# Hand-over from routing to the expert loop: order of the last router tiles, slot-index PSUM bank, early control table, first-token copies on ScalarE

A Trainium2 kernel in raw Bass, reviewed for correctness before it was run.

## The reference

~~~python
import numpy as np
import jax
import jax.numpy as jnp
def _softmax(x, axis=-1):
    return jax.nn.softmax(x, axis=axis)
def _gelu(x):
    return jax.nn.gelu(x, approximate=True)
def _silu(x):
    return jax.nn.silu(x)
def _sigmoid(x):
    return jax.nn.sigmoid(x)
def _layernorm(x, axis=-1, eps=1e-05):
    m = jnp.mean(x, axis=axis, keepdims=True)
    v = jnp.var(x, axis=axis, keepdims=True)
    return (x - m) / jnp.sqrt(v + eps)
def _scatter_add(tgt, idx, src, axis=0):
    return tgt.at[idx].add(src)
def _segment_sum(src, seg, n):
    return jax.ops.segment_sum(src, seg, n)
kernel_name = 'mk_decoder_preln_d1_seqx_r2_2489bd'
def setup_inputs(seed: int=0):
    np.random.seed(seed)
    _w = jnp.asarray
    def _rec_inputs():
        import jax
        import jax.numpy as jnp
        _rk = jax.random.key(seed)
        x = 0.002226 + 0.9996 * jax.random.normal(jax.random.fold_in(_rk, 1), (8, 100, 512), jnp.float32)
        _lenS = 100 - jax.random.randint(jax.random.fold_in(_rk, 7), (8,), 0, max(1, 100 // 4) + 1, jnp.int32)
        _lenS2 = 722 - jax.random.randint(jax.random.fold_in(_rk, 8), (8,), 0, max(1, 722 // 4) + 1, jnp.int32)
        _ctx_1024P = jax.random.normal(jax.random.fold_in(_rk, 11), (8, 16, 512), jnp.float32)
        _ctx_1024c = jax.random.dirichlet(jax.random.fold_in(_rk, 511), 0.3 * jnp.ones((16,), jnp.float32), (8, 722))
        _ctx_1024t = jnp.einsum('bsk,bkd->bsd', _ctx_1024c, _ctx_1024P)
        _ctx_1024t = _ctx_1024t * jax.lax.rsqrt(jnp.mean(jnp.square(_ctx_1024t)) + 1e-12) * 0.953939
        ctx_1024 = -0.000125008 + 0.999885 * (_ctx_1024t + 0.3 * jax.random.normal(jax.random.fold_in(_rk, 611), (8, 722, 512), jnp.float32))
        return (x, ctx_1024)
    x, ctx_1024 = _rec_inputs()
    def _L0_attn_setup():
        import jax, jax.numpy as jnp
        import numpy as np
        B, T, D = (8, 2048, 512)
        def _rg_lru(x, Wi, bi, Wg, bg, Wo, bo):
            u = jnp.einsum('btd,ed->bte', x, Wi) + bi
            g = jax.nn.sigmoid(jnp.einsum('btd,ed->bte', x, Wg) + bg)
            def step(h, gu):
                g_t, u_t = gu
                h = g_t * h + (1.0 - g_t) * u_t
                return (h, h)
            h0 = jnp.zeros((x.shape[0], x.shape[2]), dtype=u.dtype)
            _, h = jax.lax.scan(step, h0, (jnp.swapaxes(g, 0, 1), jnp.swapaxes(u, 0, 1)))
            h = jnp.swapaxes(h, 0, 1)
            return jnp.einsum('btd,ed->bte', h, Wo) + bo
        key = jax.random.key(seed)
        ks = jax.random.split(key, 7)
        s = 1.0 / np.sqrt(D)
        return {'x': jax.random.normal(ks[0], (B, T, D), dtype=jnp.float32), 'Wi': jax.random.uniform(ks[1], (D, D), jnp.float32, -s, s), 'bi': jax.random.uniform(ks[2], (D,), jnp.float32, -s, s), 'Wg': jax.random.uniform(ks[3], (D, D), jnp.float32, -s, s), 'bg': jax.random.uniform(ks[4], (D,), jnp.float32, -s, s), 'Wo': jax.random.uniform(ks[5], (D, D), jnp.float32, -s, s), 'bo': jax.random.uniform(ks[6], (D,), jnp.float32, -s, s)}
    _L0_attn_all = _L0_attn_setup()
    _L0_attn_in = {k: v for k, v in _L0_attn_all.items() if k in ('Wi', 'bi', 'Wg', 'bg', 'Wo', 'bo')}
    del _L0_attn_all
    def _L0_xattn_setup():
        import jax, jax.numpy as jnp
        import numpy as np
        B, M, N, DIM, DH, H = (8, 2048, 64, 512, 128, 8)
        INNER = DH * H
        EPS = 1e-05
        def _layernorm(x, g, b):
            mu = jnp.mean(x, axis=-1, keepdims=True)
            var = jnp.var(x, axis=-1, keepdims=True)
            return (x - mu) * jax.lax.rsqrt(var + EPS) * g + b
        key = jax.random.key(seed)
        ks = jax.random.split(key, 8)
        sd = 0.02
        return {'x': jax.random.normal(ks[0], (B, M, DIM), jnp.float32), 'latents': jax.random.normal(ks[1], (B, N, DIM), jnp.float32), 'gamma_media': jnp.ones((DIM,), jnp.float32), 'beta_media': jnp.zeros((DIM,), jnp.float32), 'gamma_lat': jnp.ones((DIM,), jnp.float32), 'beta_lat': jnp.zeros((DIM,), jnp.float32), 'Wq': jax.random.normal(ks[2], (DIM, INNER), jnp.float32) * sd, 'bq': jnp.zeros((INNER,), jnp.float32), 'Wkv': jax.random.normal(ks[3], (DIM, 2 * INNER), jnp.float32) * sd, 'bkv': jnp.zeros((2 * INNER,), jnp.float32), 'Wo': jax.random.normal(ks[4], (INNER, DIM), jnp.float32) * sd, 'bo': jnp.zeros((DIM,), jnp.float32)}
    _L0_xattn_all = _L0_xattn_setup()
    _L0_xattn_in = {k: v for k, v in _L0_xattn_all.items() if k in ('gamma_media', 'beta_media', 'gamma_lat', 'beta_lat', 'Wq', 'bq', 'Wkv', 'bkv', 'Wo', 'bo')}
    del _L0_xattn_all
    def _L0_ffn_setup():
        import jax, jax.numpy as jnp
        import numpy as np
        B, S, H, FFN, E = (2, 1024, 512, 2048, 8)
        key = jax.random.key(seed)
        k0, k1, k2, k3 = jax.random.split(key, 4)
        return {'hidden_states': jax.random.normal(k0, (B, S, H), dtype=jnp.float32), 'Wr': jax.random.normal(k1, (H, E), dtype=jnp.float32) * 0.02, 'br': jnp.zeros((E,), dtype=jnp.float32), 'W1': jax.random.normal(k2, (E, H, FFN), dtype=jnp.float32) * 0.02, 'W2': jax.random.normal(k3, (E, FFN, H), dtype=jnp.float32) * 0.02}
    _L0_ffn_all = _L0_ffn_setup()
    _L0_ffn_in = {k: v for k, v in _L0_ffn_all.items() if k in ('Wr', 'br', 'W1', 'W2')}
    del _L0_ffn_all
    return {'x': x, 'ctx_1024': ctx_1024, 'L0_attn_Wi': _L0_attn_in['Wi'], 'L0_attn_bi': _L0_attn_in['bi'], 'L0_attn_Wg': _L0_attn_in['Wg'], 'L0_attn_bg': _L0_attn_in['bg'], 'L0_attn_Wo': _L0_attn_in['Wo'], 'L0_attn_bo': _L0_attn_in['bo'], 'L0_xattn_gamma_media': _L0_xattn_in['gamma_media'], 'L0_xattn_beta_media': _L0_xattn_in['beta_media'], 'L0_xattn_gamma_lat': _L0_xattn_in['gamma_lat'], 'L0_xattn_beta_lat': _L0_xattn_in['beta_lat'], 'L0_xattn_Wq': _L0_xattn_in['Wq'], 'L0_xattn_bq': _L0_xattn_in['bq'], 'L0_xattn_Wkv': _L0_xattn_in['Wkv'], 'L0_xattn_bkv': _L0_xattn_in['bkv'], 'L0_xattn_Wo': _L0_xattn_in['Wo'], 'L0_xattn_bo': _L0_xattn_in['bo'], 'L0_ffn_Wr': _L0_ffn_in['Wr'], 'L0_ffn_br': _L0_ffn_in['br'], 'L0_ffn_W1': _L0_ffn_in['W1'], 'L0_ffn_W2': _L0_ffn_in['W2']}
def reference(x, ctx_1024, L0_attn_Wi, L0_attn_bi, L0_attn_Wg, L0_attn_bg, L0_attn_Wo, L0_attn_bo, L0_xattn_gamma_media, L0_xattn_beta_media, L0_xattn_gamma_lat, L0_xattn_beta_lat, L0_xattn_Wq, L0_xattn_bq, L0_xattn_Wkv, L0_xattn_bkv, L0_xattn_Wo, L0_xattn_bo, L0_ffn_Wr, L0_ffn_br, L0_ffn_W1, L0_ffn_W2):
    import jax
    import jax.numpy as jnp
    def _L0_attn_ref(x, Wi, bi, Wg, bg, Wo, bo):
        import jax, jax.numpy as jnp
        import numpy as np
        B, T, D = (8, 2048, 512)
        def _rg_lru(x, Wi, bi, Wg, bg, Wo, bo):
            u = jnp.einsum('btd,ed->bte', x, Wi) + bi
            g = jax.nn.sigmoid(jnp.einsum('btd,ed->bte', x, Wg) + bg)
            def step(h, gu):
                g_t, u_t = gu
                h = g_t * h + (1.0 - g_t) * u_t
                return (h, h)
            h0 = jnp.zeros((x.shape[0], x.shape[2]), dtype=u.dtype)
            _, h = jax.lax.scan(step, h0, (jnp.swapaxes(g, 0, 1), jnp.swapaxes(u, 0, 1)))
            h = jnp.swapaxes(h, 0, 1)
            return jnp.einsum('btd,ed->bte', h, Wo) + bo
        return _rg_lru(x, Wi, bi, Wg, bg, Wo, bo)
    def _L0_xattn_ref(x, latents, gamma_media, beta_media, gamma_lat, beta_lat, Wq, bq, Wkv, bkv, Wo, bo):
        import jax, jax.numpy as jnp
        import numpy as np
        B, M, N, DIM, DH, H = (8, 2048, 64, 512, 128, 8)
        INNER = DH * H
        EPS = 1e-05
        def _layernorm(x, g, b):
            mu = jnp.mean(x, axis=-1, keepdims=True)
            var = jnp.var(x, axis=-1, keepdims=True)
            return (x - mu) * jax.lax.rsqrt(var + EPS) * g + b
        b = x.shape[0]
        xn = _layernorm(x, gamma_media, beta_media)
        ln = _layernorm(latents, gamma_lat, beta_lat)
        q = ln @ Wq + bq
        kv_input = jnp.concatenate([xn, ln], axis=1)
        kv = kv_input @ Wkv + bkv
        k, v = jnp.split(kv, 2, axis=-1)
        def to_heads(t):
            return t.reshape(b, t.shape[1], H, DH).transpose(0, 2, 1, 3)
        q, k, v = (to_heads(q), to_heads(k), to_heads(v))
        q = q * DH ** (-0.5)
        sim = jnp.einsum('bhid,bhjd->bhij', q, k)
        attn = jax.nn.softmax(sim, axis=-1)
        out = jnp.einsum('bhij,bhjd->bhid', attn, v)
        out = out.transpose(0, 2, 1, 3).reshape(b, -1, INNER)
        return out @ Wo + bo
    def _L0_ffn_ref(hidden_states, Wr, br, W1, W2):
        import jax, jax.numpy as jnp
        import numpy as np
        B, S, H, FFN, E = (2, 1024, 512, 2048, 8)
        b, s, h = hidden_states.shape
        x = hidden_states.reshape(-1, h)
        route = jax.nn.sigmoid(x @ Wr + br)
        max_prob = jnp.max(route, axis=1, keepdims=True)
        max_ind = jnp.argmax(route, axis=1)
        out = jnp.zeros_like(x)
        n_experts = Wr.shape[1]
        for e in range(n_experts):
            mask = (max_ind == e)[:, None].astype(x.dtype)
            y = jax.nn.gelu(x @ W1[e], approximate=False) @ W2[e]
            out = out + mask * y
        out = out * max_prob
        return out.reshape(b, s, h)
    x = x + _L0_attn_ref(_layernorm(x, axis=-1), L0_attn_Wi, L0_attn_bi, L0_attn_Wg, L0_attn_bg, L0_attn_Wo, L0_attn_bo)
    x = x + _L0_xattn_ref(ctx_1024, _layernorm(x, axis=-1), L0_xattn_gamma_media, L0_xattn_beta_media, L0_xattn_gamma_lat, L0_xattn_beta_lat, L0_xattn_Wq, L0_xattn_bq, L0_xattn_Wkv, L0_xattn_bkv, L0_xattn_Wo, L0_xattn_bo)
    x = x + _L0_ffn_ref(_layernorm(x, axis=-1), L0_ffn_Wr, L0_ffn_br, L0_ffn_W1, L0_ffn_W2)
    return x
_drawn_inputs = setup_inputs
def setup_inputs(seed=0):
    import zlib
    import numpy as np
    out = dict(_drawn_inputs(seed))
    spreads = {'L0_xattn_gamma_media': (1.0, 0.2),
     'L0_xattn_beta_media': (0.0, 0.1),
     'L0_xattn_gamma_lat': (1.0, 0.6),
     'L0_xattn_beta_lat': (0.0, 0.523),
     'L0_xattn_bq': (0.0, 0.8),
     'L0_xattn_bkv': (0.0, 0.1),
     'L0_xattn_bo': (0.0, 0.1),
     'L0_ffn_br': (0.0, 0.1)}
    factors = {'L0_attn_bg': 7.497, 'L0_xattn_Wq': 2.812, 'L0_attn_bi': 3.016}
    for name, (base, spread) in spreads.items():
        noise = np.random.default_rng([zlib.crc32(name.encode()), seed]).standard_normal(out[name].shape)
        drawn = base * np.exp(spread * noise) if base else spread * noise
        out[name] = jnp.asarray(drawn.astype(out[name].dtype))
    for name, factor in factors.items():
        out[name] = (out[name] * factor).astype(out[name].dtype)
    return out
~~~

## The kernel before

This version passed the check below.

Parts that the change does not touch are left out, as marked.

~~~python
from contextlib import ExitStack
import numpy as np
import concourse.bass as bass
from concourse import mybir
from concourse.alu_op_type import AluOpType as ALU
F32 = mybir.dt.float32
F32R = mybir.dt.float32r
I32 = mybir.dt.int32
ACT = mybir.ActivationFunctionType
AX = mybir.AxisListType.X
B, T, D = 8, 100, 512
MEDIA = 722
HEADS, DH = 8, 128
INNER = HEADS * DH
FFN, E = 2048, 8
P = 128
ND = D // P
NTOK = B * T
EPS = 1e-5
HALF = 4
HT = HALF * T
MC = -(-MEDIA // P)
KC = MC + 1
MLAST = MEDIA - (MC - 1) * P
KEYS = MEDIA + T
KPAD = KC * P
LAT0 = P - MLAST
KLAST = KEYS - (KC - 1) * P
DUP = P // 2
assert 0 < LAT0 < T and KLAST <= DUP
SH = [412, KEYS - 412]
ROWS = HEADS * T
RT = -(-ROWS // P)
RLAST = ROWS - (RT - 1) * P
GROUPS = [[0, 1], [2, 3], [4, 5, 6]]
GW = 2 * P + RLAST
TILE = 128
NOV = NTOK // TILE
NT = -(-NTOK // P)
TLAST = NTOK - (NT - 1) * P
T_A = HT // P
OVER = HT - T_A * P
NSLOT = E + NOV + 2
LAST_SLOT = E + NOV - 1
N_CA, N_CC = 10, 12
POOL_B, DVE_B = 2, 54 + MC
CLO = 32
FC = 512
NF = FFN // FC
NREC = 3 + E
DX = D + 3
# ... lines 52 to 120 left out
def build(nc, a, out):
    mem = Memory(nc)
    ctx = ExitStack()
    def sem(name):
        return ctx.enter_context(nc.semaphore(name))
    bank = [ctx.enter_context(nc.psum_tensor(f"bank{k}", [P, 512], F32)) for k in range(8)]
    def dram(name, shape, dtype=F32):
        return nc.dram_tensor(name, shape, dtype, kind="Internal").ap()
# ... lines 129 to 204 left out
    UNITS = 2 * HEADS
# ... lines 206 to 317 left out
    ovb = mem("ovb", [P, E])
    slot_of = mem("slot_of", [P, 2, E])
    ohs = mem("ohs", [P, NT, NSLOT])
    ohi = mem("ohi", [P, NT, NSLOT], F32R)
    assert mem.at <= mem.where(zf)
    s_x = [sem(f"s_xin{b}") for b in range(B)]
# ... lines 324 to 354 left out
    s_mvx, s_rsx, s_csp, s_cs, s_xtb, s_x2t, s_lp, s_lr = (sem(n) for n in (
        "s_mvx", "s_rsx", "s_csp", "s_cs", "s_xtb", "s_x2t", "s_lp", "s_lr"))
    s_lm, s_gate, s_oh, s_rk, s_ohi, s_tp, s_idx, s_ctl = (sem(n) for n in (
        "s_lm", "s_gate", "s_oh", "s_rk", "s_ohi", "s_tp", "s_idx", "s_ctl"))
    s_w = [sem(f"s_w{k}") for k in range(4)]
    s_wh, s_wl = sem("s_wh"), sem("s_wl")
    s_gat, s_gfree, s_x3g, s_xtp, s_xth, s_xtl = (sem(n) for n in (
        "s_gat", "s_gfree", "s_x3g", "s_xtp", "s_xth", "s_xtl"))
    s_hp, s_gelu, s_htp, s_hth, s_htl, s_yp, s_yo, s_out, s_yofree = (sem(n) for n in (
        "s_hp", "s_gelu", "s_htp", "s_hth", "s_htl", "s_yp", "s_yo", "s_out", "s_yofree"))
# ... lines 365 to 371 left out
            ("N+", 0), ("X+", 0), ("X+", 1), ("X+", 2), ("X+", 3), ("S+", 1), ("S+", 2), ("N+", 1), ("X+", 4), ("X+",
            5), ("PT+", 0), ("X+", 6)]
    rest = [("X", k) for k in range(4)] + [("S", 0), ("X", 4), ("N", 0), ("X", 5), ("S", 1), ("S", 2), ("N", 1),
                                           ("PT", 0), ("X", 6)]
    after_rest = [(what[:-1], k) for what, k in plan if what in ("S+", "N+", "PT+", "X+")]
    assert sorted(rest) == sorted(after_rest)
    TB0, HI0 = KC + 2, KC + ND + 2
    TB_USES = 2 * RT
    ZB_USES = 3 * ND
    last_plan = []
    splits = {("Z", (0, 1)): [("WV", 0)], ("Z", (0, 2)): [("WV", 1)], ("Z", (0, 3)): [("WV", 2)],
              ("Z", (1, 0)): [("WV", 3)],
              ("PT", 6): [("U", 0), ("U", 1)], ("Z", (2, 0)): [("U", 2), ("WO", 0)], ("Z", (2, 1)): [("WO", 1), ("U", 3)],
              ("Z", (2, 2)): [("WO", 2), ("WO", 3)]}
    for event in plan:
        if event[0][-1] != "+":
            last_plan += [event] + splits.get(event, [])
    tail = [("V", 0), ("C", 0), ("U", 4), ("V", 1), ("U", 5), ("V", 2), ("U", 6), ("V", 3), ("V", 4), ("U", 7),
            ("V", 5), ("U", 8), ("V", 6), ("U", 9), ("V", 7), ("U", 10),
            ("Y", 0), ("A", 0), ("B", 0), ("Y", 1), ("A", 1), ("B", 1), ("T", 0), ("Y", 2), ("A", 2), ("L", 0),
            ("B", 2), ("T", 1), ("V", 8), ("U", 11), ("L", 1), ("T", 2), ("V", 9), ("U", 12), ("V", 10), ("U", 13), ("L", 2),
            ("V", 11), ("U", 14), ("V", 12), ("U", 15), ("V", 13), ("V", 14), ("V", 15),
            ("H", 0), ("H", 1), ("Y", 3), ("A", 3), ("B", 3), ("H", 2), ("Y", 4), ("A", 4), ("B", 4), ("T", 3), ("H", 3),
            ("Y", 5), ("A", 5), ("L", 3), ("B", 5), ("T", 4), ("Y", 6), ("L", 4), ("T", 5), ("y", 6), ("A", 6), ("B", 6),
            ("L", 5), ("G", 0), ("T", 6), ("L", 6), ("G", 1)]
    gate_tiles = [slice(0, NT - 1), slice(NT - 1, NT)]
    rbank = [bank[4], bank[5], bank[4], bank[5], bank[4], bank[0], bank[1]]
    def logits_of(t):
        return rbank[t][0:tile_rows(t), 0:E]
    def ot_done(unit):
        return unit + 1 + (unit >= HEADS)
    HI_USES = 2 * ND + 2 * RT
    s_pair = [(bank[0], bank[1]), (bank[2], bank[3])]
    tbank, zbank = (bank[4], bank[5]), (bank[6], bank[7])
    def rings():
        return Ring(tbank, s_tread, 0), Ring(zbank, s_zread, 1)
    def batches(eng, body, chain=None, per=0):
        with eng.Fori(0, B - 1) as b:
            if chain:
                chain.enter(b, per)
            body(b, plan)
            if chain:
                chain.leave(B - 1)
        body(B - 1, last_plan)
    def steps(run, b, events):
        for what, k in events:
            if what[-1] == "+":
                run(b + 1, [(what[:-1], k)])
            else:
                run(b, [(what, k)])
    def tcols(c):
        return c * P, min(P, KEYS - c * P)
    wparts = [(0, 0), (1, 0), (0, 1), (1, 1), (2, None), (3, None), (4, None)]
    def weights_a(k, part, three, q):
        if k < 2:
# ... lines 427 to 459 left out
    NW = len(pieces)
    last_expert = E - 1
    def slots(eng, body, chain=None, per=0):
        eng.wait_ge(s_ctl, 1)
        def run(n, e, last):
            if chain:
# ... lines 466 to 469 left out
        def expert(e):
            at = (lambda r: ctl[0:1, r, e:e + 1]) if isinstance(e, int) else (lambda r: ctl[0:1, r, bass.ds(e, 1)])
            n0 = eng.value_load(at(0), min_val=0, max_val=LAST_SLOT)
            n1 = eng.value_load(at(1), min_val=0, max_val=LAST_SLOT)
# ... lines 474 to 494 left out
    with ctx:
        block = ctx.enter_context(nc.Block())
        @block.sync
        def _(sp):
# ... lines 499 to 549 left out
            sp.wait_ge(s_calm, 3)
            sp.dma_start(d_tok[NTOK:NTOK + 1, 0:D].rearrange("o (p x) -> (o p) x", p=P), zeros[:]).then_inc(s_zout, 16)
            sp.dma_start(d_tok[NTOK:NTOK + 1, D:DX], zeros[0:1, 0:DX - D]).then_inc(s_zout, 16)
            sp.wait_ge(s_ugp, 4 * ND)
            sp.dma_start(wk[:], a["WkT"].rearrange("(h p) d -> p h d", p=P)).then_inc(s_wk, 16)
# ... lines 555 to 690 left out
            sp.dma_start(d_z[B - 1][:, 0:whole], flat[:, 0:whole]).then_inc(s_zd, 16)
            for k in range(2):
                sp.wait_ge(s_zread[k], B * (ZB_USES // 2) + 1)
            load_unit(5)
            sp.dma_start(d_z[B - 1][:, whole:HEADS * ND * T], flat[:, whole:HEADS * ND * T]).then_inc(s_zd, 16)
            reload_units(range(6, 8))
            sp.wait_ge(s_zd, 16 * (B + 2))
            reload_units(range(8, 13))
            load_weights(0, 0, range(4))
            for b in range(T_A):
                finish(b)
            reload_units(range(13, 16))
            for b in range(T_A, NT):
                finish(b)
                if b < NT - 1:
                    load_weights(0, 0, range(b + 1, b + 2))
            whole = (NT - 1) * P
            sp.wait_ge(s_gate, 1)
            sp.dma_start(d_tok[0:whole, D:D + 3].rearrange("(t p) v -> p t v", p=P), rec[:, 1:NT, 0:3],
                         allow_slow_non_contiguous=True).then_inc(s_x2out[1], 16)
            sp.wait_ge(s_gate, 2)
            sp.dma_start(d_tok[whole:NTOK, D:D + 3], rec[0:TLAST, NT, 0:3]).then_inc(s_x2out[1], 16)
            sp.wait_ge(s_yd, NT)
            sp.dma_start(first_last[:], w_src(*pieces[NW - 1][:1], 0, pieces[NW - 1][1])).then_inc(s_w[(NW - 1) % 4], 16)
            with sp.Fori(0, E - 1) as e:
                load_weights(e + 1, e + 1, range(NW))
        @block.gpsimd
        def _(pool):
            ch = Chain(pool, s_pool)
            pool.memset(raw[:], 0.0).then_inc(s_rawz, 1)
            def inv_std(dst, var, n, parts, made, at, done, scale=0.0, plus=EPS):
                pool.wait_ge(made, at)
                apart()
                if scale:
                    ch.add(pool.tensor_scalar(dst, var, scale, plus, ALU.mult, ALU.add))
                else:
                    ch.add(pool.tensor_scalar(dst, var, plus, 0.0, ALU.add, ALU.add))
                ch.join()
                ch.add(pool.tensor_tensor(dst, dst, phalf[0:parts, 0:n], ALU.pow))
                ch.join()
                pool.sem_inc(done, 1)
            def apart():
                pool.sem_inc(s_apart, 1)
            def rows_std(turn):
                inv_std(rsr[:], mvr[:, :, 1], MC, P, s_mvr, turn + 1, s_rsr)
            pool.wait_ge(s_id, 48)
            for g in range(2):
                bs = slice(HALF * g, HALF * g + HALF)
                inv_std(rsa[0:T, 0, bs], mva[0:T, 0, bs, 1], HALF, T, s_mva, g + 1, s_rsa)
# ... lines 740 to 777 left out
            def gather(rows):
                apart()
                pool.indirect_dma_start(
                    out=gat[:], out_offset=None, in_=d_tok,
                    in_offset=bass.IndirectOffsetOnAxis(ap=rows, axis=0)).then_inc(s_gat, 16)
            def slot(n, e, last):
                pool.wait_ge(s_gat, n * 16 + 32)
                apart()
                ch.add(pool.tensor_copy(idc[:], idx[:, bass.ds(n, 2, 2)]))
                ch.join()
                if not (last and e is last_expert):
                    pool.wait_ge(s_gfree, n + 2)
                    gather(idc[:, 1:2])
                pool.wait_ge(s_yo, n + 2)
                apart()
                pool.indirect_dma_start(
                    out=out, out_offset=bass.IndirectOffsetOnAxis(ap=idc[:, 0:1], axis=0),
                    in_=yo[:], in_offset=None, bounds_check=NTOK - 1, oob_is_err=False).then_inc(s_out, 16)
                pool.wait_ge(s_out, n * 16 + 16)
                pool.sem_inc(s_yofree, 1)
            gather(idx0[:])
            pool.wait_ge(s_idx, 2)
            pool.wait_ge(s_gfree, 1)
            gather(idx[:, 1:2])
            last_slot = slots(pool, slot, ch, 1)
            pool.wait_ge(s_gat, last_slot * 16 + 32)
        @block.tensor
        def _(pe):
# ... lines 806 to 1050 left out
            for b in range(NT):
                if b % HALF == 0:
                    pe.wait_ge(s_ohi, b // HALF + 1)
                r = tile_rows(b)
                last = pe.matmul(bank[5][:, 0:2], ohp[0:r, b, :], tokr[0:r, b, :], start=b == 0, stop=b == NT - 1)
            last.then_inc(s_tp, 1)
            keep_running(bank[3], wsh[0][:, 0, :], 20)
            def tokens(n):
                pe.wait_ge(s_x3g, n + 1)
                for c in range(ND):
                    last = pe.transpose(bank[4][:, c * P:(c + 1) * P], x3g[:, c * P:(c + 1) * P], ident[:])
# ... lines 1062 to 1075 left out
                            [((xg_h[:, c, :], xg_l[:, c, :]), (wsh[q][:, c, :], wsl[q][:, c, :]))
                             for c in range(ND)], True, True).then_inc(s_hp, 1)
                    elif what == "H":
                        pe.wait_ge(s_gelu, n * NF + k + 1)
                        for c in range(4):
                            last = pe.transpose(bank[2 + k % 2][:, c * P:(c + 1) * P],
                                                hid[k % 2][:, c * P:(c + 1) * P], ident[:])
                        last.then_inc(s_htp, 1)
                    elif what == "O":
                        q = piece_of[(2, k)]
                        pe.wait_ge(s_htl, n * NF + k + 1)
                        pe.wait_ge(s_wl, e * NW + q + 1)
                        if k == 0:
                            pe.wait_ge(s_yo, n + 1)
                        last = split_products(
                            pe, bank[6][:],
                            [((ht_h[k % 2][:, c, :], ht_l[k % 2][:, c, :]),
                              (wsh[q][:, c, :], wsl[q][:, c, :])) for c in range(4)], k == 0, k == NF - 1)
                        last.then_inc(s_yp, 1)
            tokens(0)
            for b in range(NT):
                if b % HALF == 0:
                    pe.wait_ge(s_ohi, b // HALF + 3)
                r = tile_rows(b)
                last = pe.matmul(bank[2][:, 0:NSLOT], ohp[0:r, b, :], ohi[0:r, b, :], start=b == 0, stop=b == NT - 1)
            last.then_inc(s_tp, 1)
            keep_running(bank[3], wsh[0][:, 0, :], 2)
            slots(pe, slot)
        @block.scalar
        def _(act):
            def high_weight(n):
                k, part = wparts[n]
                act.wait_ge((s_w3 + [s_wq, s_wq])[k], 16)
                act.copy(weights_a(k, part, w3_h, wq_h), weights_a(k, part, w3, wq)).then_inc(s_wah, 1)
            def high_rows(bs):
                for b in bs:
                    act.wait_ge(s_tpa, b + 1)
                    act.copy(xa_h[:, :, b * T:(b + 1) * T], bank[b][:, 0:ND * T].rearrange("p (c t) -> p c t", c=ND)
                             ).then_inc(s_tha, 1)
            def gates(ns):
                for n in ns:
                    w, e, half = gate_units[n]
                    if e >= 2:
                        act.wait_ge(s_hsc, e - 1)
                    act.wait_ge(s_ugp, n + 1)
                    act.activation((ug, gg)[w][e % 2][:, half * HT:(half + 1) * HT], bank[n % 4][:, 0:HT],
                                   (ACT.Identity, ACT.Sigmoid)[w], bias=ab[:, w, e:e + 1]).then_inc(s_ugs, 1)
            act.wait_ge(s_calm, 2)
            act.activation(warm[:, 1:2], warm[:, 0:1], ACT.Sigmoid)
# ... lines 1125 to 1137 left out
            def high_states(e):
                act.wait_ge(s_hsc, e + 1)
                if e == 0:
                    act.wait_ge(s_xr, B)
                act.copy(hs_h[:, e, :], hs[:, e, :]).then_inc(s_hsh, 1)
            for e in range(ND):
                if 0 < e < ND - 1:
# ... lines 1145 to 1149 left out
            for k in range(2):
                act.wait_ge(s_wk, 16)
                act.copy(wk_h[:, 4 * k:4 * k + 4, :], wk[:, 4 * k:4 * k + 4, :]).then_inc(s_wkh, 1)
            def latents(bs):
                for b in bs:
                    act.wait_ge(s_tpl, b + 1)
                    act.copy(xa_h[:, :, b * T:(b + 1) * T], tbank[b % 2][:, 0:ND * T].rearrange("p (c t) -> p c t", c=ND)
                             ).then_inc(s_tha, 1)
            tb, zb = rings()
            def run(b, events):
                for what, k in events:
                    if what == "T":
                        if isinstance(b, int) and b == 0:
                            t, _, n = tb.take()
                            act.wait_ge(s_tb, n)
                            c0, w = tcols(k)
                            act.copy(xt_h[:, :, c0:c0 + w], t[:].rearrange("p (c n) -> p c n", c=ND)[:, :, 0:w]
                                     ).then_inc(s_hi, 1)
                        else:
# ... lines 1169 to 1171 left out
                    elif what == "X":
# ... lines 1173 to 1175 left out
                        if k < KC - 1:
                            act.copy(xn_h[:, k, :], raw[:, k, :]).then_inc(s_xnh, 1)
                        else:
                            act.copy(xn_h[0:DUP, k, :], raw[0:DUP, k, :])
                            act.copy(xn_l[:, k, :], raw[:, k, :]).then_inc(s_xnh, 1)
                    elif what == "Q":
                        if k == 0:
                            act.wait_ge(s_qb, b * 16 + 16)
                            if not isinstance(b, int) or b > 0:
                                act.wait_ge(s_s, b * RT)
                        act.copy(qt_h[:, k, 0:ROWS].rearrange("p (h t) -> p h t", h=HEADS), qf[:, :, k, :]
                                 ).then_inc(s_hi, 1)
                    elif what == "S" and k == RT - 1:
# ... lines 1189 to 1231 left out
                    elif what == "WV":
                        act.wait_ge(s_wvd, 16)
                        act.copy(wv_h[:, k, :], wv[:, k, :]).then_inc(s_wvh, 1)
                    elif what == "WO":
                        act.wait_ge(s_wod, 16)
                        act.wait_ge(s_qread, B * 3 * ND)
                        act.copy(wo_h[:, 2 * k:2 * k + 2, :], wo[:, 2 * k:2 * k + 2, :]).then_inc(s_woh, 1)
                    elif what == "U":
                        high_unit(k)
            def high_unit(j):
                act.wait_ge(s_zl[zr_of[j]], 16 * loads_of(j))
                if j >= 4:
                    act.wait_ge(s_vp, freed_by(zh_of, j))
                act.copy(z_h[zh_of[j]][:], zr[zr_of[j]][:]).then_inc(s_zh, 1)
            def high_weights(e, q):
                act.wait_ge(s_w[q % 4], e * 32 + 16 * (q // 4) + 16)
                made_in_place = isinstance(e, int) and (e, q) == (0, NW - 1)
                act.copy(wsh[q][:], (first_last if made_in_place else stage[q % 4])[:]).then_inc(s_wh, 1)
            def finish(events):
                for what, k in events:
                    if what == "V":
# ... lines 1253 to 1258 left out
                        if k == HEADS - 1:
                            act.wait_ge(s_oth, HEADS)
                            act.copy(ot_h[:, :, 0:OVER], ot_h[:, :, HT:HT + OVER]).then_inc(s_oth, 1)
                    elif what == "U":
                        high_unit(k)
                    elif what == "T":
                        act.wait_ge(s_xtb, k + 1)
                        r = tile_rows(k)
                        act.copy(x2t[k % 2][:, :, 0:r], rbank[k][:].rearrange("p (c t) -> p c t", c=ND)[:, :, 0:r]
                                 ).then_inc(s_x2t, 1)
                    elif what == "G":
# ... lines 1270 to 1282 left out
            for u, (what, half, h, dc) in enumerate(q_units):
# ... lines 1284 to 1291 left out
                elif by_act[u]:
# ... lines 1293 to 1298 left out
                    act.activation(st[k][:, :, dc, :], bank[u % 4][:, 0:HT].rearrange("p (b t) -> p b t", b=HALF),
                                   ACT.Identity, scale=float(DH) ** -0.5).then_inc(s_qe, 1)
                if what == "k" and dc == ND - 1:
                    run(0, early.get((half, h), []))
                    if not half and h >= HALF:
                        latents([h])
                if (what, h, dc) == ("k", HEADS - 1, ND - 1):
                    act.wait_ge(s_cp, half + 1)
                    act.activation(c8[0:HEADS, half, :], zbank[half][CLO:CLO + HEADS, 0:HT], ACT.Identity,
                                   scale=float(DH) ** -0.5).then_inc(s_ce, 1)
            act.activation(warm[:, 1:2], warm[:, 0:1], ACT.Exp)
            act.wait_ge(s_zout, 32)
# ... lines 1311 to 1316 left out
            finish(tail)
            def tokens(n):
                act.wait_ge(s_xtp, n + 1)
                act.copy(xg_h[:], bank[4][:].rearrange("p (c t) -> p c t", c=ND)).then_inc(s_xth, 1)
            def slot(n, e, last):
                for what, k in slot_plan:
                    if what == "W":
                        if last and e is not last_expert:
                            which, f = pieces[k]
                            act.wait_ge((s_hp, s_yp)[which - 1], n * NF + f + 1)
                            high_weights(e + 1, k)
                    elif what == "X":
                        tokens(n + 1)
                    elif what == "M":
                        act.wait_ge(s_hp, n * NF + k + 1)
                        act.activation(hid[k % 2][:], bank[k % 2][:], ACT.Gelu).then_inc(s_gelu, 1)
                    elif what == "H":
                        act.wait_ge(s_htp, n * NF + k + 1)
                        act.copy(ht_h[k % 2][:], bank[2 + k % 2][:].rearrange("p (c t) -> p c t", c=4)
                                 ).then_inc(s_hth, 1)
            act.wait_ge(s_yd, NT)
            high_weights(0, 4)
            for q in range(5, NW):
                high_weights(0, q)
            tokens(0)
            slots(act, slot)
        @block.vector
        def _(dve):
            ch = Chain(dve, s_dve)
            def stats(st, mv, src):
                ch.add(dve.bn_stats(st, src))
                ch.join()
                return ch.add(dve.bn_aggr(mv, st))
            def tally(s):
                ch.join()
                dve.sem_inc(s, 1)
            def rows_stats(turn, part):
                dve.wait_ge(s_raw[part], turn * 16 * (1 + part) + 16 * (1 + part))
                for c in range(part * MC // 2, (part + 1) * MC // 2):
                    r = MLAST if c == MC - 1 else P
                    ch.add(dve.bn_stats(str_[0:r, c, :], raw[0:r, c, :]))
                if part == 0:
                    return
                ch.join()
                dve.sem_inc(s_apart, 1)
                for c in range(MC):
                    r = MLAST if c == MC - 1 else P
                    ch.add(dve.bn_aggr(mvr[0:r, c, :], str_[0:r, c, :]))
                tally(s_mvr)
            def rows_norm(turn, part):
                if part == 0:
# ... lines 1368 to 1385 left out
            def low_rows(b, n, src, done):
                dve.wait_ge(s_tha, n + 1)
                part = (slice(None), slice(None), slice(b * T, (b + 1) * T))
                low(xa_l[part], src[:, 0:ND * T].rearrange("p (c t) -> p c t", c=ND), xa_h[part]
                    ).then_inc(done, 1)
# ... lines 1391 to 1396 left out
            def first_stats(bs):
# ... lines 1398 to 1401 left out
                for b in bs:
                    ch.add(dve.bn_aggr(mva[0:T, 0, b, :], sta[0:T, b, :]))
                tally(s_mva)
            def first_norm(half):
                dve.wait_ge(s_rsa, half + 1)
# ... lines 1407 to 1596 left out
            def finish(events):
                for what, k in events:
# ... lines 1599 to 1632 left out
                    elif what == "C":
                        dve.wait_ge(s_csp, 1)
                        dve.tensor_scalar(ncs[:], bank[3][:, 0:E], -1.0, None, ALU.mult).then_inc(s_cs, 1)
                    elif what == "L":
                        dve.wait_ge(s_lp, b + 1)
# ... lines 1638 to 1662 left out
            for u, (what, half, h, dc) in enumerate(q_units):
# ... lines 1664 to 1670 left out
                if (what, half, h) == ("q", 1, HEADS - 1):
                    dve.wait_ge(s_qp, u + 1)
                    ch.add(dve.memset(cqn[:], 0.0))
                    tally(s_padq)
                elif what == "k":
                    k, uses = stage_of(half, h)
                    if not by_act[u]:
# ... lines 1678 to 1682 left out
                        dve.tensor_scalar(st[k][:, :, dc, :], bank[u % 4][:, 0:HT].rearrange("p (b t) -> p b t", b=HALF),
                                          float(DH) ** -0.5, None, ALU.mult).then_inc(s_qd, 1)
                    if dc == ND - 1:
                        run(0, early.get((half, h), []))
# ... lines 1687 to 1692 left out
            for k in range(3):
                ch.add(dve.memset(pr[k][:, KEYS:KPAD], 0.0))
            tally(s_padp)
            run(0, rest)
            batches(dve, batch, ch, DVE_B)
            finish(tail)
            def norm_tokens(n):
                dve.wait_ge(s_gat, n * 16 + 16)
                ch.add(dve.tensor_scalar(x3g[:], gat[:, 0:D], gat[:, D:D + 1], gat[:, D + 1:D + 2], ALU.subtract, ALU.mult))
                tally(s_x3g)
            def keep_tokens(n):
                ch.add(dve.tensor_copy(x2g[:], gat[:, 0:D]))
                ch.add(dve.tensor_copy(pg[:], gat[:, D + 2:D + 3]))
                tally(s_gfree)
            def split_tokens(n):
                dve.wait_ge(s_xth, n + 1)
# ... lines 1709 to 1718 left out
            ch.add(dve.tensor_tensor(oh[t, 0:NT], desc[t, 1], kmx[t].unsqueeze(2).broadcast_to([P, NT, E]), ALU.is_equal))
            tally(s_oh)
            dve.wait_ge(s_rk, 1)
            ch.add(dve.tensor_tensor_scan(upto[:].rearrange("p e b -> p (e b)"), inner[:].rearrange("p e b -> p (e b)"),
# ... lines 1723 to 1729 left out
            for part in range(2):
                bs = slice(part * HALF, min((part + 1) * HALF, NT))
                n = [P, bs.stop - bs.start, P]
                ch.add(dve.tensor_tensor(ohp[:, bs, :], iota[:, 1:P + 1].unsqueeze(1).broadcast_to(n),
                                         rank0[:, bs].unsqueeze(2).broadcast_to(n), ALU.is_equal))
                tally(s_ohi)
            ch.add(dve.tensor_tensor(tmp[t], bank[0][t, 0:NT * E].rearrange("p (b e) -> p b e", e=E),
                                     upto[t, :, 0:NT].rearrange("p e b -> p b e"), ALU.add))
            ch.add(dve.tensor_tensor(cmp_[:], upto[:, :, NT].unsqueeze(1).broadcast_to([P, NOV, E]),
                                     sizes[:].unsqueeze(2).broadcast_to([P, NOV, E]), ALU.is_gt))
            ch.join()
            dve.wait_ge(s_tp, 1)
            ch.add(dve.tensor_scalar(idx0[:], bank[5][:, 0:1], float(NTOK), None, ALU.add))
            tally(s_idx)
            low_weights(0, 4)
            ch.add(dve.tensor_tensor(tmp[t], tmp[t], oh[t, 0:NT].bitcast(F32), ALU.mult))
            ch.add(dve.reduce_sum(ovc[:], cmp_[:].rearrange("p j e -> p e j"), AX))
            ch.join()
            ch.add(dve.reduce_sum(rank[t, :], tmp[t], AX))
            ch.join()
            ch.add(dve.tensor_tensor(cmr[t], rank[t].unsqueeze(1).broadcast_to([P, NOV, NT]),
                                     sizes[t].unsqueeze(2).broadcast_to([P, NOV, NT]), ALU.is_ge))
            ch.join()
            ch.add(dve.reduce_sum(jt[t, :], cmr[t].rearrange("p j b -> p b j"), AX))
            ch.add(dve.tensor_tensor_scan(ove[:], ones8[:], ovc[:], 0.0, ALU.mult, ALU.add))
            ch.join()
            ch.add(dve.tensor_tensor(ovb[:], ove[:], ovc[:], ALU.subtract))
            ch.add(dve.tensor_tensor(slot_of[:, 1, :], ove[:], eid[:, 0, :], ALU.add))
            ch.add(dve.scalar_tensor_tensor(pin[t, :], jt[t, :], -float(TILE), rank[t, :], ALU.mult, ALU.add))
            ch.join()
            ch.add(dve.tensor_tensor(slot_of[:, 0, :], ovb[:], eid[:, 0, :], ALU.add))
            def positions(part):
                bs = slice(part * HALF, min((part + 1) * HALF, NT))
                ch.add(dve.tensor_tensor(ohp[t, bs, :], iota[t, 0:P].unsqueeze(1).broadcast_to([P, bs.stop - bs.start, P]),
                                         pin[t, bs].unsqueeze(2).broadcast_to([P, bs.stop - bs.start, P]), ALU.is_equal))
            positions(0)
            ch.join()
            ch.add(dve.tensor_tensor(tmp[t], oh[t, 0:NT].bitcast(F32), slot_of[t, 0:1, :].broadcast_to([P, NT, E]), ALU.mult))
            ch.join()
            ch.add(dve.reduce_sum(pb[t, :], tmp[t], AX))
            ch.join()
            ch.add(dve.tensor_tensor(pb[t, :], pb[t, :], jt[t, :], ALU.add))
            ch.join()
            norm_tokens(0)
            ch.add(dve.tensor_tensor(ohs[t], iota[t, 0:NSLOT].unsqueeze(1).broadcast_to([P, NT, NSLOT]),
                                     pb[t].unsqueeze(2).broadcast_to([P, NT, NSLOT]), ALU.is_equal))
            ch.join()
            ch.add(dve.tensor_tensor(ohi[t], ohs[t], tokv[t].unsqueeze(2).broadcast_to([P, NT, NSLOT]), ALU.mult))
            tally(s_ohi)
            positions(1)
            tally(s_ohi)
            split_tokens(0)
            keep_tokens(0)
            dve.wait_ge(s_tp, 2)
            ch.add(dve.tensor_scalar(idx[:], bank[2][:, 0:NSLOT], float(NTOK), None, ALU.add))
            tally(s_idx)
            ch.add(dve.tensor_copy(ctl[:], slot_of[:]))
            tally(s_ctl)
            dve.sem_inc(s_yo, 1)
            def slot(n, e, last):
                for what, k in slot_plan:
                    if what == "G":
                        dve.wait_ge(s_xtp, n + 1)
                        norm_tokens(n + 1)
                    elif what == "K":
                        dve.wait_ge(s_yo, n + 2)
                        keep_tokens(n + 1)
                    elif what == "W":
                        if last and e is not last_expert:
                            low_weights(e + 1, k)
                    elif what == "X":
                        split_tokens(n + 1)
                    elif what == "H":
                        dve.wait_ge(s_hth, n * NF + k + 1)
                        low(ht_l[k % 2][:], bank[2 + k % 2][:].rearrange("p (c t) -> p c t", c=4), ht_h[k % 2][:]
                            ).then_inc(s_htl, 1)
                    elif what == "R":
                        dve.wait_ge(s_yp, n * NF + NF)
                        dve.wait_ge(s_yofree, n + 1)
                        dve.scalar_tensor_tensor(yo[:], bank[6][:], pg[:], x2g[:], ALU.mult, ALU.add
                                                 ).then_inc(s_yo, 1)
            low_weights(0, 5)
            low_weights(0, 6)
            low_weights(0, 7)
            slots(dve, slot, ch, 3)
def kernel(**inputs):
    from concourse import bacc
    from concourse.bass_utils import run_bass_kernel_spmd
    src = {k: np.ascontiguousarray(v) for k, v in inputs.items()}
    t = np.ascontiguousarray
    rows = (np.arange(P)[:, None] + P * np.arange(NT) < NTOK)[:, :, None]
    arrays = {
        "x": src["x"], "ctx": src["ctx_1024"],
        "WiT": t(src["L0_attn_Wi"].T), "WgT": t(src["L0_attn_Wg"].T), "WoT": t(src["L0_attn_Wo"].T),
        "ab": t(np.stack([src["L0_attn_bi"], src["L0_attn_bg"]]).reshape(2, ND, P).transpose(2, 0, 1)),
        "bo_a": src["L0_attn_bo"],
        "ctxT": t(src["ctx_1024"].transpose(0, 2, 1)),
        "gbm": t(np.stack([src["L0_xattn_gamma_media"], src["L0_xattn_beta_media"]]).reshape(2, ND, P).transpose(2, 0, 1)),
        "gm": src["L0_xattn_gamma_media"], "bm": src["L0_xattn_beta_media"],
        "gl": src["L0_xattn_gamma_lat"], "bl": src["L0_xattn_beta_lat"],
        "Wq": src["L0_xattn_Wq"], "bq": t(src["L0_xattn_bq"].reshape(HEADS, P).T),
        "WkT": t(src["L0_xattn_Wkv"][:, :INNER].T), "Wv": t(src["L0_xattn_Wkv"][:, INNER:]),
        "bk": t(src["L0_xattn_bkv"][:INNER].reshape(HEADS, P).T),
        "bv": t(src["L0_xattn_bkv"][INNER:].reshape(HEADS, P).T), "Wo_x": src["L0_xattn_Wo"], "bo_x": src["L0_xattn_bo"],
        "Wr": src["L0_ffn_Wr"], "br": src["L0_ffn_br"], "W1": src["L0_ffn_W1"], "W2": src["L0_ffn_W2"],
        "ident": np.eye(P, dtype=np.float32),
        "phalf": np.full((P, 16), -0.5, np.float32),
        "mask8": np.broadcast_to(np.eye(HEADS, dtype=np.float32), (P, HEADS, HEADS)).copy(),
        "desc": np.stack([np.where(rows, np.arange(E, 0, -1), k * (E + 1)) for k in range(2)], 1).astype(np.float32),
        "eid": np.broadcast_to(np.arange(E, dtype=np.float32), (P, NT, E)).copy(),
        "tokv": np.arange(-NTOK, NT * P - NTOK, dtype=np.float32).reshape(NT, P).T.copy(),
        "before": np.triu(np.ones((P, P), np.float32), 1) - np.float32(1),
        "inner": np.broadcast_to((np.arange(NT + 1) > 0).astype(np.float32), (P, E, NT + 1)).copy(),
        "sizes": np.broadcast_to(TILE * np.arange(1, NOV + 1, dtype=np.float32), (P, NOV)).copy(),
        "ones": np.ones((P, P), np.float32),
        "iota": np.broadcast_to(np.arange(P + 1, dtype=np.float32), (P, P + 1)).copy(),
    }
    nc = bacc.Bacc("TRN2", target_bir_lowering=False, num_devices=1)
    aps, feed = {}, {}
    for name, arr in arrays.items():
        feed[f"in_{name}"] = arr
        aps[name] = nc.dram_tensor(f"in_{name}", arr.shape, mybir.dt.from_np(arr.dtype), kind="ExternalInput").ap()
    out = nc.dram_tensor("out", (B, T, D), F32, kind="ExternalOutput").ap()
# ... lines 1853 to 1856 left out
~~~

## The change

The change shortens the path from the router to the first expert slot. The slot bounds in `ctl` are published as soon as `slot_of` is known. The first slot's residual rows and gate are copied out of `gat` by the scalar engine instead of the vector engine, and the slot-index matmul moves to bank 6 so that the expert loop's early banks do not depend on its read. The last router transpose runs ahead of the first gate batch, and weight prefetch for the later experts is held until the first token gather has been used.

~~~diff
--- before.py
+++ after.py
@@ -392,9 +392,9 @@
             ("B", 2), ("T", 1), ("V", 8), ("U", 11), ("L", 1), ("T", 2), ("V", 9), ("U", 12), ("V", 10), ("U", 13), ("L", 2),
             ("V", 11), ("U", 14), ("V", 12), ("U", 15), ("V", 13), ("V", 14), ("V", 15),
             ("H", 0), ("H", 1), ("Y", 3), ("A", 3), ("B", 3), ("H", 2), ("Y", 4), ("A", 4), ("B", 4), ("T", 3), ("H", 3),
             ("Y", 5), ("A", 5), ("L", 3), ("B", 5), ("T", 4), ("Y", 6), ("L", 4), ("T", 5), ("y", 6), ("A", 6), ("B", 6),
-            ("L", 5), ("G", 0), ("T", 6), ("L", 6), ("G", 1)]
+            ("L", 5), ("T", 6), ("G", 0), ("L", 6), ("G", 1)]
     gate_tiles = [slice(0, NT - 1), slice(NT - 1, NT)]
     rbank = [bank[4], bank[5], bank[4], bank[5], bank[4], bank[0], bank[1]]
     def logits_of(t):
         return rbank[t][0:tile_rows(t), 0:E]
@@ -711,8 +711,9 @@
             sp.wait_ge(s_gate, 2)
             sp.dma_start(d_tok[whole:NTOK, D:D + 3], rec[0:TLAST, NT, 0:3]).then_inc(s_x2out[1], 16)
             sp.wait_ge(s_yd, NT)
             sp.dma_start(first_last[:], w_src(*pieces[NW - 1][:1], 0, pieces[NW - 1][1])).then_inc(s_w[(NW - 1) % 4], 16)
+            sp.wait_ge(s_x3g, 1)
             with sp.Fori(0, E - 1) as e:
                 load_weights(e + 1, e + 1, range(NW))
         @block.gpsimd
         def _(pool):
@@ -1096,9 +1097,9 @@
             for b in range(NT):
                 if b % HALF == 0:
                     pe.wait_ge(s_ohi, b // HALF + 3)
                 r = tile_rows(b)
-                last = pe.matmul(bank[2][:, 0:NSLOT], ohp[0:r, b, :], ohi[0:r, b, :], start=b == 0, stop=b == NT - 1)
+                last = pe.matmul(bank[6][:, 0:NSLOT], ohp[0:r, b, :], ohi[0:r, b, :], start=b == 0, stop=b == NT - 1)
             last.then_inc(s_tp, 1)
             keep_running(bank[3], wsh[0][:, 0, :], 2)
             slots(pe, slot)
         @block.scalar
@@ -1337,8 +1338,11 @@
             act.wait_ge(s_yd, NT)
             high_weights(0, 4)
             for q in range(5, NW):
                 high_weights(0, q)
+            act.wait_ge(s_gat, 16)
+            act.copy(pg[:], gat[:, D + 2:D + 3])
+            act.copy(x2g[:], gat[:, 0:D]).then_inc(s_gfree, 1)
             tokens(0)
             slots(act, slot)
         @block.vector
         def _(dve):
@@ -1757,8 +1761,11 @@
             ch.add(dve.tensor_tensor(slot_of[:, 1, :], ove[:], eid[:, 0, :], ALU.add))
             ch.add(dve.scalar_tensor_tensor(pin[t, :], jt[t, :], -float(TILE), rank[t, :], ALU.mult, ALU.add))
             ch.join()
             ch.add(dve.tensor_tensor(slot_of[:, 0, :], ovb[:], eid[:, 0, :], ALU.add))
+            ch.join()
+            ch.add(dve.tensor_copy(ctl[:], slot_of[:]))
+            tally(s_ctl)
             def positions(part):
                 bs = slice(part * HALF, min((part + 1) * HALF, NT))
                 ch.add(dve.tensor_tensor(ohp[t, bs, :], iota[t, 0:P].unsqueeze(1).broadcast_to([P, bs.stop - bs.start, P]),
                                          pin[t, bs].unsqueeze(2).broadcast_to([P, bs.stop - bs.start, P]), ALU.is_equal))
@@ -1778,14 +1785,11 @@
             tally(s_ohi)
             positions(1)
             tally(s_ohi)
             split_tokens(0)
-            keep_tokens(0)
             dve.wait_ge(s_tp, 2)
-            ch.add(dve.tensor_scalar(idx[:], bank[2][:, 0:NSLOT], float(NTOK), None, ALU.add))
+            ch.add(dve.tensor_scalar(idx[:], bank[6][:, 0:NSLOT], float(NTOK), None, ALU.add))
             tally(s_idx)
-            ch.add(dve.tensor_copy(ctl[:], slot_of[:]))
-            tally(s_ctl)
             dve.sem_inc(s_yo, 1)
             def slot(n, e, last):
                 for what, k in slot_plan:
                     if what == "G":
@@ -1810,8 +1814,9 @@
                                                  ).then_inc(s_yo, 1)
             low_weights(0, 5)
             low_weights(0, 6)
             low_weights(0, 7)
+            dve.wait_ge(s_gfree, 1)
             slots(dve, slot, ch, 3)
 def kernel(**inputs):
     from concourse import bacc
     from concourse.bass_utils import run_bass_kernel_spmd
~~~

## The check

The check is the build for the chip, then a run in the instruction-level simulator with its race detector on. The run must end, and the outputs must be finite and agree with the reference within bounds. The ways it can end:

A. it passes
B. a data race: two accesses to the same memory (SBUF, PSUM or DRAM) that nothing orders, a PSUM bank conflict among them
C. a semaphore race: a wait that different increments can meet, or an increment or clear that is not ordered with a wait and can change what the wait sees
D. deadlock or hang: instructions wait on each other for ever, whether the build finds the cycle, the simulator stops, or the run times out
E. NaN or inf turns up in an output or on the way
F. wrong values: finite, but they differ from the reference by more than the check allows
G. a read of memory that was never written or still holds another tile's data, or an access out of bounds
H. the build refuses the kernel: no space, an operand or instruction that the hardware rules do not allow, or a check of the builder such as low-precision accumulation
I. the chip stops the program with an error

## The review, before the run

**`s_ctl` moved earlier.** This is the riskiest part, because every engine enters `slots` through `eng.wait_ge(s_ctl, 1)`. Before, that wait also implied that `split_tokens(0)`, `keep_tokens(0)` and the `idx` read of PSUM were finished. Each of these needs another edge now.
- The `ctl` source: both halves of `slot_of` are joined before `tensor_copy(ctl[:], slot_of[:])`, and `tally` joins again. Safe.
- The `idx` read: in bank 2 it would have raced with slot 0's "H" transposes into `bank[2 + k % 2]`. It now sits in bank 6, whose next writer is "O", guarded at k = 0 by `pe.wait_ge(s_yo, n + 1)`. The first `s_yo` increment is `dve.sem_inc(s_yo, 1)`, after `tally(s_idx)` has joined the read. Closed.
- Pool still waits `s_idx` 2 before its second gather and before `slots`.
- The `xg_l` wait of the first matmuls is in omitted lines. Slots n ≥ 1 never had `s_ctl` to lean on, so the per-slot code must carry that wait already.

**Bank 6, earlier users.** It was a Z bank and may serve in the tail. The new writer follows `pe.wait_ge(s_ohi, 3)`, which DVE raises after its whole tail. ScalarE reads of head outputs come before the projections that consume `ot_h`. The Trainium skill's PSUM page says engines collide per bank and quadrant; no other engine uses bank 6 at that moment. The group starts with `start=b == 0`, and 16 columns fit.

**`gat`.** Its first contents are read by DVE (`norm_tokens(0)`) and ACT (the two copies). The second gather waits `s_idx` 2 and `s_gfree` 1. DVE's read is joined before `s_x3g`, and so before `s_idx` 2. ACT's reads precede its `s_gfree` increment. Both readers are covered.

**`pg` and `x2g`.** ACT writes them, and "R" reads them after `dve.wait_ge(s_gfree, 1)`. The `pg` copy has no increment of its own; the later `x2g` copy carries it. ScalarE is strict FIFO in the Trainium skill's TensorE page, and the passing version already does this with the `xn_h[0:DUP...]` copy followed by the `xn_l` copy carrying `s_xnh`. The later `keep_tokens` writes are ordered by the same wait.

**`s_gfree` now has two incrementers.** ACT gives 1; DVE gives 2 and up, in "K". DVE passes `wait_ge(s_gfree, 1)` before `slots`, so its increments cannot meet Pool's first wait. DVE's 2 also follows `s_gat` 32, hence Pool's wait. Pool's slot n waits n + 2, met by `keep_tokens(n + 1)`. Counts agree.

**`s_gat`.** ACT waits 16. The second gather cannot start until ACT has raised `s_gfree`, so only the first gather can meet that wait.

**`s_x3g` on SP.** Only DVE increments it. `norm_tokens(0)` needs expert 0's weights and the first gather, and SP issues everything for both before the new wait. No cycle.

**ACT order.** The new `s_gat` wait precedes `tokens(0)`, which already needed `s_x3g` and thus `s_gat`. No new dependency closes a loop.

**Tail swap.** T6 now precedes G0. T6 writes `x2t[0]`, last read by L4. PE issues L4 before T6's transposes, so `s_xtb` 7 should cover that reuse without G0. T6 uses bank 1, and L5 uses bank 0. G0 needs tiles 0 to 5 only, so the list remains a valid serial order; `s_gate` still goes 1, then 2.

**Chain count.** A slot has one `ch.add` in `norm_tokens` and two in `keep_tokens`, matching `slots(dve, slot, ch, 3)`. Dropping `keep_tokens(0)` changes only the straight-line part.

**Numerics.** An fp32 copy replaces an fp32 copy. `s_gat` completes only after the rows have landed, so nothing unwritten is read.

**Least trusted.** The omitted memory map: ACT writes `pg` and `x2g` earlier than DVE did, so an alias with routing scratch would race. The first gather follows the index result on DVE, so all attention-time users are already ordered before the write. Only scratch used by DVE after `idx0` could conflict, and nothing shown suggests such sharing.

Chances: A 86%, B 6%, C 2%, D 2%, E 0.5%, F 1.5%, G 1%, H 0.5%, I 0.5%.

Forecast: A

## The result

The version passed the check. It also gave the right result on a Trainium2 chip.

## An earlier try

An earlier version of this change failed with a data race:

~~~text
PsumBankConflict: PSUM bank conflict (core 0): PE WRITE(bank2) and the earlier DVE READ(bank2) both use PSUM bank 2, partitions 0-31, and nothing orders them: the earlier instruction is DVE instruction #1242 and engine PE is only synchronized with DVE instructions through #1241. Two engines may not access one 2048-byte PSUM bank within the same 32-partition quadrant at the same time, reads included and whether or not their bytes overlap (here partitions 0-127 on DVE and 0-127 on PE): the bank is one single-ported RAM per partition and the hardware does not arbitrate. On trn2 the NEFF runs to completion and NRT reports TRAINIUM_NC_ERROR_TYPE_PSUM_COLLISION (NRT_EXEC_COMPLETED_WITH_ERR, code 1004), a colliding read can return corrupted data and a colliding Activation or DVE write is mostly dropped; measured for every pairing of a PE write, an Activation read or write and a DVE read or write in one block, clean across quadrants and across banks. Order the two with a semaphore wait, or put them on different banks. (neuron-cc's scheduler fences such pairs, in a pass concourse does not run; Tile serializes the accesses to each PSUM bank.)
[cut]
~~~

From that version to this one:

~~~diff
--- before.py
+++ after.py
@@ -1092,19 +1092,19 @@
                             pe, bank[6][:],
                             [((ht_h[k % 2][:, c, :], ht_l[k % 2][:, c, :]),
                               (wsh[q][:, c, :], wsl[q][:, c, :])) for c in range(4)], k == 0, k == NF - 1)
                         last.then_inc(s_yp, 1)
             tokens(0)
             for b in range(NT):
                 if b % HALF == 0:
                     pe.wait_ge(s_ohi, b // HALF + 3)
                 r = tile_rows(b)
-                last = pe.matmul(bank[2][:, 0:NSLOT], ohp[0:r, b, :], ohi[0:r, b, :], start=b == 0, stop=b == NT - 1)
+                last = pe.matmul(bank[6][:, 0:NSLOT], ohp[0:r, b, :], ohi[0:r, b, :], start=b == 0, stop=b == NT - 1)
             last.then_inc(s_tp, 1)
             keep_running(bank[3], wsh[0][:, 0, :], 2)
             slots(pe, slot)
         @block.scalar
         def _(act):
             def high_weight(n):
                 k, part = wparts[n]
                 act.wait_ge((s_w3 + [s_wq, s_wq])[k], 16)
                 act.copy(weights_a(k, part, w3_h, wq_h), weights_a(k, part, w3, wq)).then_inc(s_wah, 1)
@@ -1781,19 +1781,19 @@
             ch.add(dve.tensor_tensor(ohs[t], iota[t, 0:NSLOT].unsqueeze(1).broadcast_to([P, NT, NSLOT]),
                                      pb[t].unsqueeze(2).broadcast_to([P, NT, NSLOT]), ALU.is_equal))
             ch.join()
             ch.add(dve.tensor_tensor(ohi[t], ohs[t], tokv[t].unsqueeze(2).broadcast_to([P, NT, NSLOT]), ALU.mult))
             tally(s_ohi)
             positions(1)
             tally(s_ohi)
             split_tokens(0)
             dve.wait_ge(s_tp, 2)
-            ch.add(dve.tensor_scalar(idx[:], bank[2][:, 0:NSLOT], float(NTOK), None, ALU.add))
+            ch.add(dve.tensor_scalar(idx[:], bank[6][:, 0:NSLOT], float(NTOK), None, ALU.add))
             tally(s_idx)
             dve.sem_inc(s_yo, 1)
             def slot(n, e, last):
                 for what, k in slot_plan:
                     if what == "G":
                         dve.wait_ge(s_xtp, n + 1)
                         norm_tokens(n + 1)
                     elif what == "K":
                         dve.wait_ge(s_yo, n + 2)
~~~

## Which parts matter

Each of these was run through the same check:

- the change without its part at lines 715 to 715 (from `with sp.Fori(0, E - 1) as e:`) of the kernel before: passed the check
- the change without its part at lines 1100 to 1100 (from `last = pe.matmul(bank[2][:, 0:NSLOT], ohp[0:r, b, :], ohi[0:r, b, :], `) of the kernel before: produced NaN or inf ("output 0 (8, 100, 512): relative error nan (under 2e-2 is asked for); farthest at (0, 0, 0): nan for -2.127578020095825; 409600 of 409600 elements are not finite")
- the change without its part at lines 1341 to 1341 (from `tokens(0)`) of the kernel before: deadlocked ("DeadlockException: Deadlock detected! / simulate(): machine quiescent with 5 timeline(s) still parked — deadlock: /   core 0 I-4070: parked on SemWait { wait: SyncWait { sync_type: semaphore, id: 251, ant_name: Some("s_htl"), wait_mode: sem_ge_reg, wait_value: None, wait_reg: Some("PE_tmp_4038") }, receive_overhead_ns: 12 }")

## Why

**What the earlier move of `s_ctl` took away.** In the kernel before, DVE read the slot indices from bank 2, joined in `tally(s_idx)`, and only then raised `s_ctl`. PE's `eng.wait_ge(s_ctl, 1)` in `slots` therefore ordered slot 0's "H" transposes into `bank[2 + k % 2]` after that read. With `s_ctl` raised right after `slot_of`, the edge is gone.

The earlier try shows it. It kept the index matmul and its read in bank 2 and failed with "PE WRITE(bank2) and the earlier DVE READ(bank2)". The tool does not print the source lines. However, the only difference from that try to the passing version is the bank of this matmul and this read, so the pair is pinned down well.

**Why bank 6 holds.** The next writer of bank 6 that the printed code shows is "O", and at k = 0 it waits `pe.wait_ge(s_yo, n + 1)`, which is 1 in slot 0. The first increment is `dve.sem_inc(s_yo, 1)`, after `tally(s_idx)` has joined the read. In later slots "R" both reads bank 6 and raises `s_yo`, so the same guard serves. The group has NSLOT = 8 + 6 + 2 = 16 columns and begins with `start=b == 0`.

Writer and reader must move together. With the matmul left in bank 2 and the read in bank 6, all 409600 output elements were not finite. That run shows the coupling, not the ordering. What bank 6 held then, and how that became NaN, is not settled.

**The ACT copies and `s_gfree`.** Pool waits `s_gfree` 1 before its second gather, and DVE waits `dve.wait_ge(s_gfree, 1)` before `slots`. With `keep_tokens(0)` removed, every DVE increment of `s_gfree` lies inside `slots`, behind that wait. ACT's `act.copy(x2g[:], gat[:, 0:D]).then_inc(s_gfree, 1)` must supply the 1.

The run without the ACT lines deadlocked. In DVE's code the `s_gfree` wait stands before the slot body that raises `s_htl` in "H". PE passes `s_ctl`, goes on into slot 0 and parks on `s_htl`, the semaphore that the message names. So PE waits for DVE, and DVE for an increment that no longer exists. The other four parked timelines are not named.

**`gat`.** DVE's read in `norm_tokens(0)` is joined before `s_x3g`, hence before `s_idx` 2. ACT's two reads come no later than the copy that raises `s_gfree`. Pool waits for both before it overwrites `gat`. ACT's `act.wait_ge(s_gat, 16)` can be met only by the first gather, since the second needs ACT's own increment.

**`pg` and `x2g`.** "R" reads them after DVE's `s_gfree` wait. The chain from ACT through `s_hth`, `s_htl` and `s_yp` would seem to order that read as well, so this one wait may be redundant (not run).

**`s_x3g` on SP.** The version without it also passed. It is not needed for correctness in this check. Nothing shown measures its effect on time.

**Tail order.** T6 writes `x2t[0]`, whose last reader should be L4, which stands earlier in the list. G0 covers only tiles 0 to 5. No run isolates this swap. The race detector on the full version accepted it, but most of the lines for "G" and "L" are left out.

**Not settled.** The memory map is left out, so that `pg` and `x2g` share no space with live routing scratch rests on the passing run alone. The same goes for the earlier users of bank 6, most of whose lines are left out.

## On a chip

The version also gave the right result on a Trainium2 chip, so for that run nothing stays open about its values. The Trainium skill's PSUM page says a bank collision is not arbitrated and depends on accesses overlapping in time, so the ordering claim rests on the race detector and the semaphores in the code rather than on one clean chip run; nothing shown speaks of speed.

## The review in hindsight

The forecast was right. The step that decided it was asking what the old `s_ctl` wait had implied besides `ctl`: "in bank 2 it would have raced with slot 0's "H" transposes into `bank[2 + k % 2]`", closed by "guarded at k = 0 by `pe.wait_ge(s_yo, n + 1)`". The earlier try failed with exactly that pair of engines on bank 2.

The `s_gfree` count was also right: ACT gives 1 and DVE's increments come later. The run without ACT's lines hung as that count implies.

One step was sound and one small flaw remains. For the unsignalled `pg` copy the review leaned on ScalarE being strict FIFO, and the `xn_h`/`xn_l` precedent, which the review also named, supports the same step: the increment on the later `x2g` copy covers the earlier `pg` copy on the same engine. On SP's `s_x3g` wait it showed only that no cycle forms; it did not ask whether the wait protects anything, and the run without it passed.

## What to carry to other kernels

When a semaphore increment is moved earlier, list everything that stood before it in its engine's order and find a new edge for each item, PSUM reads included. Moving a result to another bank can replace a lost edge; check then that the new bank's earlier users are ordered before the new write, that its next user on any engine waits on something raised after the read, and that writer and reader move together. When an increment moves to another engine, check that the first wait can still be met from outside the code it gates.
